# A change to a kernel

A Trainium2 kernel in raw Bass. Each change is traced through the code before it is run; then its result is given, and at the end why.

## The inputs

The reference program's inputs, by name, type and shape:

~~~text
L0_attn_hidden_states: float32 [4, 1024, 256]
L0_attn_q_w: float32 [256, 2048]
L0_attn_k_w: float32 [256, 2048]
L0_attn_v_w: float32 [256, 2048]
L0_attn_q_conv_w: float32 [2048, 4]
L0_attn_k_conv_w: float32 [2048, 4]
L0_attn_v_conv_w: float32 [2048, 4]
L0_attn_f_w1: float32 [256, 128]
L0_attn_f_w2: float32 [128, 2048]
L0_attn_b_w: float32 [256, 16]
L0_attn_A_log: float32 [16]
L0_attn_dt_bias: float32 [2048]
L0_attn_g_w1: float32 [256, 128]
L0_attn_g_w2: float32 [128, 2048]
L0_attn_g_b2: float32 [2048]
L0_attn_o_norm_w: float32 [128]
L0_attn_o_w: float32 [2048, 256]
L0_ffn_Wr: float32 [16, 256]
L0_ffn_bias: float32 [16]
L0_ffn_Wg: float32 [16, 256, 128]
L0_ffn_Wu: float32 [16, 256, 128]
L0_ffn_Wd: float32 [16, 128, 256]
L0_ffn_sWg: float32 [256, 128]
L0_ffn_sWu: float32 [256, 128]
L0_ffn_sWd: float32 [128, 256]
~~~

## The kernel

This version passes the check below. Parts that the changes do not touch are left out, as marked.

~~~python
from contextlib import ExitStack
import numpy as np
import concourse.bass as bass
from concourse import mybir
FP = mybir.dt.float32
U32 = mybir.dt.uint32
ALU = mybir.AluOpType
ACT = mybir.ActivationFunctionType
B, T, D = 4, 1024, 256
H, DK = 16, 128
P = 128
KT = D // P
NCH = T // P
TAPS = 4
HALO = TAPS - 1
W = P + HALO
LEVELS = 7
HALF = P // 2
PRIMED = 1
E = 16
I = 128
EPS_NORM, EPS_L2, EPS_TOPK, EPS_LN = 1e-5, 1e-6, 1e-9, 1e-5
def build(nc, a, out):
    ctx = ExitStack()
    with ctx:
        def sb(name, shape, dt=FP):
            return ctx.enter_context(nc.sbuf_tensor(name, shape, dt))
        def ps(name):
            return ctx.enter_context(nc.psum_tensor(name, [P, 512], FP))
        def sem(name):
            return ctx.enter_context(nc.semaphore(name))
        def sems(name, n):
            return [sem(f"{name}{k}") for k in range(n)]
        XT = KT * (NCH + 1) * B * W
        XF = NCH * B * P
        arena = sb("arena", [P, XT + 2 * XF])
        xT = arena[:, 0:XT].rearrange("p (k c b w) -> p k c b w", k=KT, c=NCH + 1, b=B)
# ... lines 38 to 42 left out
        ow = sb("ow", [P, H, D])
        wqkv = sb("wqkv", [P, 3, KT, DK])
# ... lines 45 to 52 left out
        ident = sb("ident", [P, P])
        ones = sb("ones", [P, 1])
# ... lines 55 to 57 left out
        qkd = sb("qkd", [P, 4, B, P])
        pre = sb("pre", [P, 2, B, P])
        sq = sb("sq", [P, 2, B, P])
        fsp = sb("fsp", [P, 4, B, P])
        FQ = sb("FQ", [P, 2, B, P])
        KR = sb("KR", [P, B, P])
        PB = sb("PB", [P, B * (P - 1)])
        NT = sb("NT", [P, LEVELS, B, P])
        XL = sb("XL", [P, LEVELS, B, P])
        TM = sb("TM", [P, B, P])
        TT = sb("TT", [P, B, P])
        AT = sb("AT", [P, B, P])
        R = sb("R", [P, B, P])
        U = sb("U", [P, B, P])
        KRt = sb("KRt", [P, B, P])
        S = sb("S", [P, B, P])
        gt = sb("gt", [P, B, P])
        G = sb("G", [P, B, P])
# ... lines 76 to 81 stand in the diff
        flatN = NT[:].rearrange("p l b n -> p (l b n)")
        flatZ = XL[:].rearrange("p l b n -> p (l b n)")
        xn = flatN[:, 0:1024].rearrange("p (b n) -> p b n", b=B)
# ... lines 85 to 88 left out
        hw = [qkd[:, s] for s in range(2)]
        hT = [qkd[:, 2 + s] for s in range(2)]
# ... lines 91 to 100 left out
        top, topi, topf = (AT[:, 2, 8 * B * x:8 * B * (x + 1)].rearrange("p (b n) -> p b n", b=B) for x in range(3))
# ... lines 102 to 105 left out
        wsel = AT[:, 1, 0:2 * B * E].rearrange("p (x b e) -> p x b e", x=2, b=B)
        wexp = sb("wexp", [P, E + 1, B])
        pj = ctx.enter_context(nc.psum_tensor("pj", [P, 2, 2, 512], FP))
        b4, b5, b6, b7 = ps("b4"), ps("b5"), ps("b6"), ps("b7")
        pair = [pj[:, n].rearrange("p a (x w) -> p (a x) w", x=2) for n in range(2)]
        xnat = pre[:].rearrange("p a b n -> p (a b n)").rearrange("p (b n) -> p b n", b=B)
# ... lines 112 to 118 stand in the diff
            v = ap.rearrange("p b (m two n) -> p b m two n", two=2, n=n)
            return v[:, :, :, 0, :], v[:, :, :, 1, :]
        def part(bank, lo, n):
            return bank[:, lo:lo + B * HALF].rearrange("p (b m n) -> p b m n", b=B, n=n)
        s_const = sem("s_const")
        s_chain = {k: sem(f"s_chain_{k}") for k in ("pool", "dve", "act")}
        s_ld = sem("s_ld")
        s_xin, s_xtr, s_xcp, s_xtc, s_xfm, s_xfc = (sem(n) for n in ("s_xin", "s_xtr", "s_xcp", "s_xtc", "s_xfm", "s_xfc"))
        s_bm, s_bc, s_apm = sem("s_bm"), sem("s_bc"), sem("s_apm")
        w_loaded = sems("w_loaded", 5)
        proj_done = sems("proj_done", 5)
        tap_done = sems("tap_done", 3)
        conv_step = sems("conv_step", 3)
# ... lines 132 to 143 stand in the diff
        lvl_upd = sem("lvl_upd")
# ... lines 145 to 151 stand in the diff
            sem(n) for n in ("g_done", "o2_done", "osum_mm", "ms_done", "ms_eps", "ms_pow", "r_ready", "out_mm", "acc_done"))
        m_w = sem("m_w")
        (m_x, m_y, m_st, m_ag, m_ep, m_rs, m_x1, m_tr, m_xT, m_lg, m_lb, m_mx, m_nm, m_ex, m_de, m_rc, m_pr, m_tp, m_ti, m_tf,
         m_ts, m_te, m_tr2, m_tw, m_s0, m_s1, m_we, m_seed, m_fin, m_s2, m_st2, m_ag2, m_ep2, m_rs2, m_yo, m_out) = (
            sem(n) for n in ("m_x m_y m_st m_ag m_ep m_rs m_x1 m_tr m_xT m_lg m_lb m_mx m_nm m_ex m_de m_rc m_pr m_tp m_ti m_tf "
                             "m_ts m_te m_tr2 m_tw m_s0 m_s1 m_we m_seed m_fin m_s2 m_st2 m_ag2 m_ep2 m_rs2 m_yo m_out").split())
        gu_mm, silu_e, h_e, ht_mm, ht_e, dn_mm = (sem(n) for n in ("gu_mm", "silu_e", "h_e", "ht_mm", "ht_e", "dn_mm"))
        def wait(eng, s, value):
# ... lines 160 to 167 stand in the diff
                with eng.Fori(0, NCH - 1) as c:
                    body(h * NCH + c, h, c, h, c + 1)
                body(h * NCH + (NCH - 1), h, NCH - 1, h + 1, 0)
        def bcast(ap, shape):
            return ap.to_broadcast(shape)
        block = ctx.enter_context(nc.Block())
# ... lines 174 to 180 stand in the diff
            for dst, src in (
                (convw[:, 0, 0:H], a["q_conv_w"].rearrange("(h p) t -> p h t", p=P)),
                (convw[:, 1, 0:H], a["k_conv_w"].rearrange("(h p) t -> p h t", p=P)),
# ... lines 184 to 188 left out
                (ow[:], a["o_w"].rearrange("(h p) n -> p h n", p=P)),
                (wrn, a["Wr"]),
                (R[:, 0:2], a["f_w1"].rearrange("(k p) n -> p k n", p=P)),
# ... lines 192 to 194 left out
            ):
                sp.dma_start(dst, src, allow_slow_non_contiguous=True).then_inc(s_ld, 16)
                n += 1
            def weights(h, prev):
                for x, name in enumerate(("q_w", "k_w", "v_w")):
                    wait(sp, proj_done[x], prev)
                    sp.dma_start(wqkv[:, x], a[name].rearrange("(k p) (h n) -> p k h n", p=P, n=DK)[:, :, h, :]
                                 ).then_inc(w_loaded[x], 16)
                for x, (dst, name) in enumerate(((wf2, "f_w2"), (wg2, "g_w2"))):
                    wait(sp, proj_done[3 + x], prev)
                    sp.dma_start(dst[:], a[name].rearrange("p (h n) -> p h n", n=DK)[:, h, :]).then_inc(w_loaded[3 + x], 16)
# ... lines 206 to 226 left out
            def store(g):
                sp.wait_ge(m_yo, (g + 1) * B)
                sp.dma_start(odst[:, g], yo).then_inc(m_out, 16)
# ... lines 230 to 234 left out
            sp.wait_ge(m_out, PRIMED + 16 * NCH)
        @block.gpsimd
        def _(pool):
# ... lines 238 to 250 left out
            link(nc.gpsimd.affine_select(out=ident[:], in_=ident[:], compare_op=ALU.not_equal, fill=1.0, base=0,
                                         pattern=[[-1, P]], channel_multiplier=1))
            for l in range(LEVELS):
                n = 1 << l
                m = HALF // n
                v = mask[:, l].rearrange("p (m n) -> p m n", n=n)
                link(nc.gpsimd.affine_select(out=v, in_=v, compare_op=ALU.is_ge, fill=0.0, base=0,
                                             pattern=[[-2 * n, m], [0, n]], channel_multiplier=1))
# ... lines 259 to 273 stand in the diff
                                        ).then_inc(inv_done, 1)
                pool.wait_ge(inv_done, j + 1)
                wait(pool, cur_done, j)
                nc.gpsimd.tensor_tensor(nxt[:, 0], sinv[:, 1], beta[:, h, c, :], ALU.mult).then_inc(nxt1, 1)
                nc.gpsimd.tensor_tensor(nxt[:, 3], sinv[:, 0], sinv[:, 0], ALU.mult)
                nc.gpsimd.tensor_copy(nxt[:, 2], sinv[:, 0])
                pool.wait_ge(nxt1, j + 1)
                nc.gpsimd.tensor_tensor(nxt[:, 1], nxt[:, 0], sinv[:, 1], ALU.mult).then_inc(nxt_done, 1)
            def stage_a_keep(j, h, c):
# ... lines 283 to 293 stand in the diff
            def blocks(l):
                if l == 0:
# ... lines 296 to 307 stand in the diff
                    if l:
                        pool.wait_ge(blk_done, upto(l - 1, i))
                    nc.gpsimd.tensor_tensor(blocks(l + 1), pl[:, :, 0], pl[:, :, 1], ALU.mult).then_inc(blk_done, 1)
                    pool.wait_ge(lvl_mm, upto(l, i))
                    if l == 0:
                        pool.wait_ge(init_done, i + 1)
                    else:
                        pool.wait_ge(lvl_upd, upto(l - 1, i))
                    kl, _ = halves(KR[:], n)
                    kl = kl.rearrange("p b m n -> p (b m) n")
                    nc.gpsimd.tensor_tensor(kl, kl, bcast(pl[:, :, 1:2], [P, B * HALF // n, n]), ALU.mult)
# ... lines 319 to 329 stand in the diff
                nc.gpsimd.tensor_tensor(rr[:, 2], rr[:, 1], cur[:, 2], ALU.mult).then_inc(r_ready, 1)
            over_quads(pool, prologue, body)
# ... lines 332 to 337 left out
        def _(act):
# ... lines 339 to 342 left out
            nc.scalar.activation(negA[:, 0:H], b4[:, 0:H], ACT.Exp).then_inc(s_chain["act"], 1)
            act.wait_ge(s_chain["act"], 1)
            nc.scalar.mul(negA[:, 0:H], negA[:, 0:H], -1.0).then_inc(s_chain["act"], 1)
            nc.scalar.copy(wrT[:], b4[:, 64:64 + KT * E].rearrange("p (k e) -> p k e", k=KT)).then_inc(s_chain["act"], 1)
            nc.scalar.mul(ow[:], ow[:], onw[:]).then_inc(s_chain["act"], 1)
            act.wait_ge(s_chain["act"], 4)
            with act.Fori(0, NCH) as c:
                act.wait_ge(s_xtr, c + 1)
                act.wait_ge(s_bm, PRIMED + c)
                nc.scalar.copy(xs, pj[:, 0].rearrange("p a n -> p (a n)")).then_inc(s_xcp, 1)
                act.wait_ge(s_xfm, c + 1)
                nc.scalar.copy(xf[:, c], b5[:])
                nc.scalar.copy(xg[:, c], b6[:]).then_inc(s_xfc, 1)
                act.wait_ge(s_bm, PRIMED + c + 1)
                nc.scalar.activation(beta[:, 0:H, c, :].rearrange("p h b -> p b h"),
                                     b7[:, 0:B * H].rearrange("p (b h) -> p b h", b=B), ACT.Sigmoid).then_inc(s_bc, 1)
            def tap(x, j, h):
                act.wait_ge(proj_done[x], j + 1)
                if x == 2:
                    act.wait_ge(silu_done[0], j + 1)
                elif x == 0:
                    wait(act, silu_done[2], j)
                else:
                    wait(act, silu_done[1], j)
                nc.scalar.activation(pre[:, x % 2], pair[x % 2][:, :, 0:P], ACT.Copy, scale=convw[:, x, h, 0:1]
                                     ).then_inc(tap_done[x], 1)
            def silu(x, j):
# ... lines 370 to 375 stand in the diff
                wait(act, sums_done, j)
                if x == 0:
                    wait(act, osum_mm, PRIMED + j - 1)
                nc.scalar.activation(sq[:, x], qkd[:, x], ACT.Square).then_inc(sq_done[x], 1)
            def f_start(j, h):
                act.wait_ge(proj_done[3], j + 1)
                wait(act, f_sum, j)
                f = quad(bank_f)
                nc.scalar.activation(fsp[:, 1], f, ACT.Abs, bias=dtb[:, bass.ds(h, 1)]).then_inc(f_abs, 1)
                nc.scalar.activation(fsp[:, 0], f, ACT.Relu, bias=dtb[:, bass.ds(h, 1)]).then_inc(f_relu, 1)
            def f_e(j):
                act.wait_ge(f_abs, j + 1)
# ... lines 388 to 393 stand in the diff
                wait(act, lvl_upd, upto(0, j - 1))
                wait(act, blk_done, upto(0, j - 1))
                nc.scalar.activation(qkd[:, 3], fsp[:, 3], ACT.Exp, scale=negA[:, bass.ds(h, 1)]).then_inc(d_exp, 1)
            def gate(j, h):
                act.wait_ge(proj_done[4], j + 1)
                wait(act, g_done, j)
                nc.scalar.activation(gt[:], quad(bank_g), ACT.Tanh, bias=gb2h[:, bass.ds(h, 1)], scale=0.5).then_inc(gate_done, 1)
            def prologue(j, h, c):
# ... lines 402 to 407 left out
                silu(0, j)
                square(0, j)
                tap(2, j, h)
                silu(1, j)
                square(1, j)
                silu(2, j)
# ... lines 414 to 445 stand in the diff
            over_quads(act, prologue, body)
            with act.Fori(0, NCH) as g:
                act.wait_ge(m_tr, g + 1)
                nc.scalar.copy(x1T, pj[:, 0].rearrange("p a n -> p (a n)").rearrange("p (k n) -> p k n", k=KT)).then_inc(m_xT, 1)
# ... lines 450 to 457 left out
                with act.Fori(0, E // 2) as e2:
                    for s in range(2):
# ... lines 460 to 464 left out
                        nc.scalar.copy(hT[s], quad(b4)).then_inc(ht_e, 1)
                act.wait_ge(ht_mm, PRIMED + n0 + E + 1)
                nc.scalar.copy(hT[0], quad(b4)).then_inc(ht_e, 1)
        @block.vector
        def _(dve):
            with dve.Fori(0, NCH) as c:
                dve.wait_ge(s_xcp, PRIMED + c + 1)
# ... lines 472 to 476 left out
            def conv(x, j, h, taps=range(1, TAPS)):
                src = pair[x % 2]
                for t in taps:
                    if t == 1:
                        dve.wait_ge(tap_done[x], j + 1)
                    else:
                        dve.wait_ge(conv_step[x], 2 * j + t - 1)
                    nc.vector.scalar_tensor_tensor(
                        pre[:, x % 2], src[:, :, t:t + P], convw[:, x, h, t:t + 1], pre[:, x % 2], ALU.mult, ALU.add
                    ).then_inc(conv_done[x] if t == HALO else conv_step[x], 1)
            def f_low(j):
# ... lines 488 to 496 stand in the diff
                f_low(j)
                conv(0, j, h)
# ... lines 499 to 504 stand in the diff
                    n = 1 << l
                    pp = quad(b4).rearrange("p b (x m n) -> p b x m n", x=2, n=n)
                    mk = bcast(mask[:, l].rearrange("p (m n) -> p m n", n=n).unsqueeze(1), [P, B, HALF // n, n])
                    dve.wait_ge(lvl_mm, upto(l, i))
                    if l == 0:
                        dve.wait_ge(at_init, i + 1)
                    else:
                        dve.wait_ge(qk_done, upto(l - 1, i))
                    _, right = halves(NT[:, l], n)
                    nc.vector.tensor_tensor(right, pp[:, :, 0], mk, ALU.mult).then_inc(kk_done, 1)
                    _, right = halves(AT[:], n)
                    nc.vector.copy_predicated(right, mk.bitcast(U32), pp[:, :, 1]).then_inc(qk_done, 1)
                def x_scale(l):
# ... lines 518 to 597 stand in the diff
                dve.wait_ge(lvl_upd, upto(6, i))
# ... lines 599 to 614 stand in the diff
                    if b % 2:
                        ins.then_inc(acc_done, 1)
# ... lines 617 to 620 left out
            def normed(src, dst, st, ag, ep, rs, done, g):
                for b in range(B):
                    nc.vector.bn_stats(stats[:, b], src[:, b]).then_inc(st, 1)
# ... lines 624 to 628 left out
                nc.vector.tensor_scalar(rstd[:], mv[:, :, 1], EPS_LN, None, ALU.add).then_inc(ep, 1)
# ... lines 630 to 633 left out
            with dve.Fori(0, NCH) as g:
                dve.wait_ge(m_x, 16 * (g + 1))
                dve.wait_ge(m_seed, PRIMED + g)
                dve.wait_ge(acc_done, PRIMED + 2 * H * NCH)
                nc.vector.tensor_tensor(x1[:], xn[:], acc[:, g], ALU.add).then_inc(m_y, 1)
# ... lines 639 to 641 left out
                nc.vector.tensor_tensor(logit, b4[:, 0:B * E].rearrange("p (b e) -> p b e", b=B),
                                        bcast(rbias[:].unsqueeze(1), [P, B, E]), ALU.add).then_inc(m_lb, 1)
# ... lines 644 to 646 left out
                nc.vector.tensor_scalar(nmax[:], nmax[:], -1.0, None, ALU.mult).then_inc(m_nm, 1)
# ... lines 648 to 650 left out
                nc.vector.tensor_tensor(logit, logit, bcast(den[:, 1].unsqueeze(2), [P, B, E]), ALU.mult).then_inc(m_pr, 1)
# ... lines 652 to 661 left out
                nc.vector.tensor_tensor(tsum[:], top[:, :, 0], top[:, :, 1], ALU.add).then_inc(m_ts, 1)
                dve.wait_ge(m_ts, g + 1)
                nc.vector.tensor_scalar(tsum[:], tsum[:], EPS_TOPK, None, ALU.add).then_inc(m_te, 1)
# ... lines 665 to 667 left out
                nc.vector.tensor_tensor(tw[:], top[:, :, 0:2], bcast(tsum[:].unsqueeze(2), [P, B, 2]), ALU.mult).then_inc(m_tw, 1)
                dve.wait_ge(m_tw, g + 1)
                dve.wait_ge(m_tf, g + 1)
                for x, s in ((0, m_s0), (1, m_s1)):
                    for b in range(B):
                        nc.vector.tensor_scalar(wsel[:, x, b], iot[:], topf[:, b, x:x + 1], tw[:, b, x:x + 1],
                                                ALU.is_equal, ALU.mult).then_inc(s, 1)
                dve.wait_ge(m_s0, B * (g + 1))
                dve.wait_ge(m_s1, B * (g + 1))
                nc.vector.tensor_tensor(wexp[:, 0:E].rearrange("p e b -> p b e"), wsel[:, 0], wsel[:, 1], ALU.add).then_inc(m_we, 1)
# ... lines 678 to 696 left out
                dve.wait_ge(m_out, PRIMED + 16 * g)
                for half in range(2):
                    ins = nc.vector.tensor_copy(yo[:, 2 * half:2 * half + 2].rearrange("p b n -> p (b n)"), (b5, b6)[half][:])
                ins.then_inc(m_s2, 1)
                dve.wait_ge(m_s2, PRIMED + g + 1)
                normed(yo, yo, m_st2, m_ag2, m_ep2, m_rs2, m_yo, g)
        @block.tensor
        def _(pe):
            def mm(o, l, r, start=True, stop=True, **kw):
                return nc.tensor.matmul(o, l, r, start=start, stop=stop, **kw)
# ... lines 707 to 713 left out
            with pe.Fori(0, NCH) as c:
                pe.wait_ge(s_xin, 16 * (c + 1))
                pe.wait_ge(s_xcp, PRIMED + c)
# ... lines 717 to 720 left out
                pe.wait_ge(s_xcp, PRIMED + c + 1)
                pe.wait_ge(s_xfc, PRIMED + c)
                for bank, w in ((b5, 0), (b6, 2)):
                    for k in range(KT):
                        ins = mm(bank[:], R[:, w + k], xs[:, k * 512:(k + 1) * 512], start=(k == 0), stop=(k == KT - 1))
                ins.then_inc(s_xfm, 1)
                pe.wait_ge(s_bc, PRIMED + c)
                pe.wait_ge(s_xtc, c + 1)
                for b in range(B):
                    for k in range(KT):
                        ins = mm(b7[:, b * H:(b + 1) * H], xs[:, k * 512 + b * P:k * 512 + (b + 1) * P], bw[:, k],
                                 start=(k == 0), stop=(k == KT - 1))
# ... lines 733 to 776 stand in the diff
                    n = 1 << l
# ... lines 778 to 784 stand in the diff
                    right = FQ[:].rearrange("p x b (m two n) -> p x b m two n", two=2, n=n)[:, :, :, :, 1, :]
                    for b in range(B):
                        ins = mm(quad(b4)[:, b], KR[:, b], right[:, :, b])
                    ins.then_inc(lvl_mm, 1)
                def x_(l):
# ... lines 790 to 800 stand in the diff
                    ins.then_inc(x_mm, 1)
# ... lines 802 to 821 stand in the diff
                        pe.wait_ge(x_done, upto(l, i))
                        _, right = halves(TT[:], 1 << l)
# ... lines 824 to 848 stand in the diff
                t_(2)
# ... lines 850 to 858 stand in the diff
                t_(4)
                proj(2, j, hn, cn, (0,))
                tt_(4)
                x_(5)
# ... lines 863 to 903 stand in the diff
            with pe.Fori(0, NCH) as g:
                pe.wait_ge(m_x1, B * (g + 1))
                for k in range(KT):
                    for b in range(B):
                        ins = nc.tensor.transpose(pj[:, 0, k, b * P:(b + 1) * P], x1[:, b, k * P:(k + 1) * P], ident[:])
                ins.then_inc(m_tr, 1)
                pe.wait_ge(m_s2, PRIMED + g)
                for half in range(2):
                    ins = mm((b5, b6)[half][:], ident[:], x1[:, 2 * half:2 * half + 2].rearrange("p b n -> p (b n)"),
                             start=True, stop=False, skip_group_check=True)
                ins.then_inc(m_seed, 1)
# ... lines 915 to 970 left out
~~~

## The check

Each version is built for the chip and then run in the instruction-level simulator with its race detector on. The run must end, and the outputs must be finite and agree with the reference within bounds. A version can fail by a data race, a semaphore race, a deadlock, NaN or inf, wrong values, a read of memory that it has not written, or a refusal by the build. The simulator fills memory that was never written with NaN and refuses most reads of bytes that still belong to an earlier tile. The race detector takes semaphore waits and drains, with what follows from them, as order. Queue order serves between TensorE's matmuls and transposes, except in the row-tile case below; on another engine it does not order a compute instruction's write after an earlier compute instruction's read, whatever the distance. It also counts as data races, when nothing orders them, two engines on one PSUM bank and 32-partition quadrant, reads included; two matmuls from different row tiles of one tiling mode into one bank and quadrant; and two Pool instructions in which different Q7 cores both read or both write the same 16 partitions, the cores being counted from each operand's start partition. A wait on an engine's compute instruction covers its earlier compute instructions. Most reads of SBUF or PSUM bytes last written under another tensor's name are refused, padding included.

## Change 1, to the kernel above

~~~diff
--- before.py
+++ after.py
@@ -76,6 +76,7 @@
         onesrow, alog = KRt[0:1, 0], KRt[0:1, 1, 0:H]
         nxt = sb("nxt", [P, 4, B])
         cur = sb("cur", [P, 4, B])
+        qk = sb("qk", [P, B])
         ssum = sb("ssum", [P, 2, B])
         sinv = sb("sinv", [P, 2, B])
         rr = sb("rr", [P, 3, B])
@@ -112,7 +113,8 @@
         xs = fsp[:, 0:2].rearrange("p a b n -> p (a b n)")
         gu = pair
         bank_f, bank_g = pj[:, 1, 0], pj[:, 1, 1]
-        sums_qk = pj[:, 0, 0, 0:2 * B].rearrange("p (x b) -> p x b", x=2)
+        sums_qk = bank_f[:, 0:3 * B].rearrange("p (x b) -> p x b", x=3)
+        sums_o = bank_f[:, 3 * B:4 * B]
         def quad(bank):
             return bank[:, 0:512].rearrange("p (b n) -> p b n", b=B)
         def halves(ap, n):
@@ -132,12 +134,14 @@
         conv_done = sems("conv_done", 3)
         silu_done = sems("silu_done", 3)
         sq_done = sems("sq_done", 2)
+        qk_prod = sem("qk_prod")
         sums_done, sums_read, inv_done, nxt1, nxt_done, cur_done = (
             sem(n) for n in ("sums_done", "sums_read", "inv_done", "nxt1", "nxt_done", "cur_done"))
+        cur_beta = sem("cur_beta")
         f_abs, f_relu, f_exp, f_ln, f_w1, f_sub, f_add, f_sum, d_exp, d_done, gate_done = (
             sem(n) for n in ("f_abs", "f_relu", "f_exp", "f_ln", "f_w1", "f_sub", "f_add", "f_sum", "d_exp", "d_done", "gate_done"))
-        init_done, tt_init, diag_done, vt_done, at_init, vp_done = (
-            sem(n) for n in ("init_done", "tt_init", "diag_done", "vt_done", "at_init", "vp_done"))
+        init_done, tm_init, tt_init, vt_done, at_init, vp_done = (
+            sem(n) for n in ("init_done", "tm_init", "tt_init", "vt_done", "at_init", "vp_done"))
         x_mm, x_done, t_mm, t_add, kr_init = (sem(n) for n in ("x_mm", "x_done", "t_mm", "t_add", "kr_init"))
         lvl_mm = sem("lvl_mm")
         blk_done = sem("blk_done")
@@ -145,7 +149,7 @@
         kk_done = sem("kk_done")
         qk_done = sem("qk_done")
         tt_mm = sem("tt_mm")
-        tt_ready = sem("tt_ready")
+        tt_copied = sem("tt_copied")
         krt_mm, krt_done, y_mm, r_done, u_mm, u_done, o_mm, s_mm, s_done = (
             sem(n) for n in ("krt_mm", "krt_done", "y_mm", "r_done", "u_mm", "u_done", "o_mm", "s_mm", "s_done"))
         g_done, o2_done, osum_mm, ms_done, ms_eps, ms_pow, r_ready, out_mm, acc_done = (
@@ -160,8 +164,8 @@
             if isinstance(value, int) and value <= 0:
                 return
             eng.wait_ge(s, value)
-        def upto(l, i, first=0, last=LEVELS - 1):
-            return i * (last - first + 1) + (l - first + 1)
+        def upto(l, i, levels=LEVELS):
+            return i * levels + (l + 1)
         def over_quads(eng, stage_a, body):
             stage_a(0, 0, 0)
             with eng.Fori(0, H) as h:
@@ -174,7 +178,7 @@
         names = ("q", "k", "v")
         @block.sync
         def _(sp):
-            for s in (o_mm, r_ready, acc_done, s_done, o2_done, osum_mm, s_bm, s_xcp, s_xfc, s_bc, m_seed, m_s2, m_out,
+            for s in (o_mm, r_ready, acc_done, s_done, o2_done, osum_mm, ms_done, s_bm, s_xcp, s_xfc, s_bc, m_seed, m_s2, m_out,
                       h_e, ht_e, ht_mm):
                 sp.sem_inc(s, PRIMED)
             n = 0
@@ -259,15 +263,17 @@
                 link(nc.gpsimd.affine_select(out=v, in_=v, compare_op=ALU.is_ge, fill=0.0, base=n - 1,
                                              pattern=[[2 * n, m], [0, n]], channel_multiplier=-1))
             nc.gpsimd.memset(acc[:], 0.0).then_inc(s_const, 1)
-            def stage_a(j, h, c):
-                pool.wait_ge(f_w1, j + 1)
-                nc.gpsimd.tensor_tensor(fsp[:, 3], fsp[:, 1], fsp[:, 3], ALU.subtract).then_inc(f_sub, 1)
+            def softplus_add(j):
                 pool.wait_ge(f_relu, j + 1)
                 pool.wait_ge(f_sub, j + 1)
                 nc.gpsimd.tensor_tensor(fsp[:, 3], fsp[:, 3], fsp[:, 0], ALU.add).then_inc(f_add, 1)
+            def softplus_sum(j):
                 pool.wait_ge(f_add, j + 1)
                 pool.wait_ge(f_ln, j + 1)
                 nc.gpsimd.tensor_tensor(fsp[:, 3], fsp[:, 3], fsp[:, 2], ALU.add).then_inc(f_sum, 1)
+            def stage_a_prod(j):
+                pool.wait_ge(silu_done[1], j + 1)
+                nc.gpsimd.tensor_tensor(fsp[:, 2], qkd[:, 0], qkd[:, 1], ALU.mult).then_inc(qk_prod, 1)
             def stage_a_cols(j, h, c):
                 pool.wait_ge(sums_read, j + 1)
                 nc.gpsimd.tensor_tensor(sinv[:], ssum[:], mhalf[:, 0:2 * B].rearrange("p (x b) -> p x b", x=2), ALU.pow
@@ -283,11 +289,20 @@
                 pool.wait_ge(d_exp, j + 1)
                 nc.gpsimd.tensor_tensor(qkd[:, 3, :, 0], qkd[:, 3, :, 0], bcast(keep[:, bass.ds(c, 1)], [P, B]), ALU.mult
                                         ).then_inc(d_done, 1)
+            def init(j):
+                pool.wait_ge(silu_done[1], j + 1)
+                pool.wait_ge(d_done, j + 1)
+                pool.wait_ge(o_mm, PRIMED + j)
+                nc.gpsimd.tensor_tensor(FQ[:, 0], qkd[:, 1], qkd[:, 3], ALU.mult)
+                nc.gpsimd.tensor_tensor(FQ[:, 1], qkd[:, 0], qkd[:, 3], ALU.mult).then_inc(init_done, 1)
             def prologue(j, h, c):
                 pool.wait_ge(s_bc, PRIMED + NCH)
-                stage_a(j, h, c)
+                softplus_add(j)
+                softplus_sum(j)
                 stage_a_keep(j, h, c)
+                stage_a_prod(j)
                 stage_a_cols(j, h, c)
+                init(j)
             off = [0]
             for l in range(LEVELS):
                 off.append(off[-1] + B * (HALF >> l))
@@ -296,12 +311,6 @@
                     return qkd[:, 3].rearrange("p b n -> p (b n)")
                 return PB[:, off[l - 1]:off[l]]
             def body(i, h, c, hn, cn):
-                pool.wait_ge(silu_done[1], i + 1)
-                pool.wait_ge(o_mm, PRIMED + i)
-                pool.wait_ge(d_done, i + 1)
-                nc.gpsimd.tensor_tensor(FQ[:, 0], qkd[:, 1], qkd[:, 3], ALU.mult)
-                pool.wait_ge(silu_done[0], i + 1)
-                nc.gpsimd.tensor_tensor(FQ[:, 1], qkd[:, 0], qkd[:, 3], ALU.mult).then_inc(init_done, 1)
                 for l in range(LEVELS):
                     n = 1 << l
                     pl = blocks(l).rearrange("p (m two) -> p m two", two=2)
@@ -319,11 +328,15 @@
                     fr = FQ[:].rearrange("p x b (m two n) -> p x (b m) two n", two=2, n=n)[:, :, :, 1, :]
                     nc.gpsimd.tensor_tensor(fr, fr, bcast(pl[:, :, 0:1].unsqueeze(1), [P, 2, B * HALF // n, n]), ALU.mult
                                             ).then_inc(lvl_upd, 1)
-                    if l == 1:
-                        stage_a(i + 1, hn, cn)
+                    if l == 2:
+                        softplus_add(i + 1)
                     if l == 3:
+                        softplus_sum(i + 1)
+                    if l == 5:
                         stage_a_keep(i + 1, hn, cn)
+                stage_a_prod(i + 1)
                 stage_a_cols(i + 1, hn, cn)
+                init(i + 1)
                 pool.wait_ge(ms_eps, i + 1)
                 nc.gpsimd.tensor_tensor(rr[:, 1], rr[:, 0], mhalf[:, 0:B], ALU.pow).then_inc(ms_pow, 1)
                 pool.wait_ge(ms_pow, i + 1)
@@ -370,6 +383,7 @@
                 act.wait_ge(conv_done[x], j + 1)
                 wait(act, init_done, j)
                 wait(act, vt_done, j)
+                wait(act, qk_prod, j)
                 nc.scalar.activation(qkd[:, x], pre[:, x % 2], ACT.Silu).then_inc(silu_done[x], 1)
             def square(x, j):
                 act.wait_ge(silu_done[x], j + 1)
@@ -388,6 +402,7 @@
                 nc.scalar.activation(fsp[:, 1], fsp[:, 1], ACT.Exp, scale=-1.0).then_inc(f_exp, 1)
             def f_l(j):
                 act.wait_ge(f_exp, j + 1)
+                wait(act, sums_done, j)
                 nc.scalar.activation(fsp[:, 2], fsp[:, 1], ACT.Ln, bias=1.0).then_inc(f_ln, 1)
             def f_d(j, h):
                 act.wait_ge(f_sum, j + 1)
@@ -414,32 +429,23 @@
                 gate(j, h)
             def body(i, h, c, hn, cn):
                 j = i + 1
-                def tt(l):
-                    act.wait_ge(tt_mm, upto(l, i))
-                    nc.scalar.copy(TT[:], quad(b7)).then_inc(tt_ready, 1)
                 f_start(j, hn)
-                tt(0)
                 f_e(j)
-                tt(1)
                 f_l(j)
                 tap(0, j, hn)
-                tt(2)
                 f_d(j, hn)
-                tt(3)
                 tap(1, j, hn)
                 silu(0, j)
-                tt(4)
                 square(0, j)
-                tt(5)
                 silu(1, j)
                 square(1, j)
                 tap(2, j, hn)
                 act.wait_ge(krt_mm, i + 1)
                 nc.scalar.copy(KRt[:], quad(b4)).then_inc(krt_done, 1)
-                silu(2, j)
                 act.wait_ge(u_mm, i + 1)
                 nc.scalar.copy(U[:], quad(b5)).then_inc(u_done, 1)
-                act.wait_ge(g_done, i + 1)
+                silu(2, j)
+                act.wait_ge(o_mm, PRIMED + i + 1)
                 act.wait_ge(sums_done, j + 1)
                 nc.scalar.activation(sq[:, 0], quad(b6), ACT.Square).then_inc(o2_done, 1)
                 gate(j, hn)
@@ -488,9 +494,12 @@
                 dve.wait_ge(f_exp, j + 1)
                 wait(dve, d_exp, j)
                 nc.vector.tensor_scalar(fsp[:, 3], fsp[:, 1], 1.0, 1.0, ALU.add, ALU.subtract).then_inc(f_w1, 1)
+                dve.wait_ge(f_w1, j + 1)
+                nc.vector.tensor_tensor(fsp[:, 3], fsp[:, 1], fsp[:, 3], ALU.subtract).then_inc(f_sub, 1)
             def sums(j):
                 dve.wait_ge(sums_done, j + 1)
                 wait(dve, nxt_done, j)
+                nc.vector.tensor_copy(qk[:], sums_qk[:, 2])
                 nc.vector.tensor_scalar(ssum[:, 1], sums_qk[:, 1], EPS_L2, None, ALU.add)
                 nc.vector.tensor_scalar(ssum[:, 0], sums_qk[:, 0], EPS_L2, float(DK), ALU.add, ALU.mult).then_inc(sums_read, 1)
             def prologue(j, h, c):
@@ -499,6 +508,29 @@
                 conv(1, j, h)
                 conv(2, j, h)
                 sums(j)
+                init_k(j)
+                init_t(j)
+                init_cols(j)
+                init_rest(j)
+            def init_k(j):
+                dve.wait_ge(silu_done[1], j + 1)
+                wait(dve, krt_mm, j)
+                nc.vector.tensor_copy(KR[:], qkd[:, 1]).then_inc(kr_init, 1)
+                nc.vector.tensor_copy(TM[:], bcast(ident[:].unsqueeze(1), [P, B, P])).then_inc(tm_init, 1)
+            def init_t(j):
+                wait(dve, u_mm, j)
+                nc.vector.tensor_copy(TT[:], bcast(ident[:].unsqueeze(1), [P, B, P])).then_inc(tt_init, 1)
+            def init_cols(j):
+                dve.wait_ge(nxt_done, j + 1)
+                nc.vector.tensor_copy(cur[:, 0], nxt[:, 0])
+                nc.vector.tensor_scalar(cur[:, 1], nxt[:, 1], -1.0, None, ALU.mult).then_inc(cur_beta, 1)
+            def init_rest(j):
+                dve.wait_ge(vt_done, j + 1)
+                dve.wait_ge(cur_beta, j + 1)
+                nc.vector.tensor_tensor(R[:], quad(b7), bcast(cur[:, 0].unsqueeze(2), [P, B, P]), ALU.mult).then_inc(vp_done, 1)
+                dve.wait_ge(sums_read, j + 1)
+                nc.vector.tensor_tensor(AT[:], bcast(ident[:].unsqueeze(1), [P, B, P]), bcast(qk[:].unsqueeze(2), [P, B, P]),
+                                        ALU.mult).then_inc(at_init, 1)
             def body(i, h, c, hn, cn):
                 j = i + 1
                 def level(l):
@@ -518,80 +550,81 @@
                     n = 1 << l
                     dve.wait_ge(x_mm, upto(l, i))
                     left, _ = halves(XL[:, l], n)
-                    src = halves(quad(b5), n)[0] if l == 0 else part(b5, 0, n)
-                    nc.vector.tensor_tensor(left, src,
+                    x = halves(quad(b5), n)[0] if l == 0 else part(b5, 0, n)
+                    nc.vector.tensor_tensor(left, x,
                                             bcast(cur[:, 1].unsqueeze(2).unsqueeze(3), [P, B, HALF // n, n]),
                                             ALU.mult).then_inc(x_done, 1)
                 def add_t(l):
                     n = 1 << l
                     left, _ = halves(TM[:], n)
                     if l == 0:
+                        dve.wait_ge(tm_init, i + 1)
                         dve.wait_ge(x_done, upto(0, i))
-                        dve.wait_ge(tt_init, i + 1)
                         new, _ = halves(XL[:, 0], n)
                     else:
-                        dve.wait_ge(t_mm, upto(l, i, 1, LEVELS - 2))
-                        dve.wait_ge(t_add, upto(l - 1, i, 0, LEVELS - 2))
+                        dve.wait_ge(t_mm, i * (LEVELS - 2) + l)
+                        dve.wait_ge(t_add, upto(l - 1, i, LEVELS - 1))
                         new = part(b6, 0, n)
                     nc.vector.tensor_tensor(left, left, new, ALU.add).then_inc(t_add, 1)
-                def add_tt():
-                    dve.wait_ge(tt_mm, upto(6, i))
-                    dve.wait_ge(tt_ready, upto(5, i))
-                    _, right = halves(TT[:], HALF)
-                    nc.vector.tensor_tensor(right, right, part(b7, 0, HALF), ALU.add).then_inc(tt_ready, 1)
-                dve.wait_ge(o_mm, PRIMED + i)
-                dve.wait_ge(silu_done[1], i + 1)
-                nc.vector.tensor_copy(KR[:], qkd[:, 1]).then_inc(kr_init, 1)
-                nc.vector.tensor_copy(TM[:], bcast(ident[:].unsqueeze(1), [P, B, P])).then_inc(tt_init, 1)
+                def copy_tt(l):
+                    n = 1 << l
+                    dve.wait_ge(tt_mm, upto(l, i))
+                    if l == 0:
+                        dve.wait_ge(tt_init, i + 1)
+                    else:
+                        dve.wait_ge(tt_copied, upto(l - 1, i))
+                    _, right = halves(TT[:], n)
+                    if l < LEVELS - 1:
+                        _, new = halves(quad(b7), n)
+                        nc.vector.tensor_copy(right, new).then_inc(tt_copied, 1)
+                    else:
+                        nc.vector.tensor_tensor(right, right, part(b7, 0, n), ALU.add).then_inc(tt_copied, 1)
                 dve.wait_ge(nxt_done, i + 1)
                 dve.wait_ge(r_ready, PRIMED + i)
-                nc.vector.tensor_copy(cur[:, 0], nxt[:, 0])
-                nc.vector.tensor_scalar(cur[:, 1], nxt[:, 1], -1.0, None, ALU.mult)
                 nc.vector.tensor_scalar(cur[:, 2], nxt[:, 2], 0.5, None, ALU.mult)
                 nc.vector.tensor_scalar(cur[:, 3], nxt[:, 3], 1.0 / DK, None, ALU.mult).then_inc(cur_done, 1)
-                dve.wait_ge(diag_done, i + 1)
-                nc.vector.tensor_tensor(AT[:], quad(b7), bcast(ident[:].unsqueeze(1), [P, B, P]), ALU.mult).then_inc(at_init, 1)
-                dve.wait_ge(vt_done, i + 1)
-                dve.wait_ge(cur_done, i + 1)
-                nc.vector.tensor_tensor(R[:], quad(b5), bcast(cur[:, 0].unsqueeze(2), [P, B, P]), ALU.mult).then_inc(vp_done, 1)
                 level(0)
-                level(1)
                 x_scale(0)
                 add_t(0)
+                level(1)
+                copy_tt(0)
+                x_scale(1)
+                level(2)
+                add_t(1)
                 f_low(j)
-                x_scale(1)
-                add_t(1)
-                level(2)
-                conv(0, j, hn, (1,))
+                copy_tt(1)
                 x_scale(2)
                 level(3)
                 add_t(2)
-                conv(0, j, hn, (2,))
+                conv(0, j, hn, (1, 2))
+                copy_tt(2)
                 x_scale(3)
+                level(4)
+                add_t(3)
                 conv(0, j, hn, (3,))
-                add_t(3)
-                level(4)
-                conv(1, j, hn, (1,))
+                copy_tt(3)
                 x_scale(4)
                 level(5)
                 add_t(4)
-                conv(1, j, hn, (2,))
+                conv(1, j, hn, (1, 2))
+                copy_tt(4)
                 x_scale(5)
                 level(6)
                 add_t(5)
                 conv(1, j, hn, (3,))
+                copy_tt(5)
                 x_scale(6)
-                conv(2, j, hn, (1,))
-                add_tt()
-                conv(2, j, hn, (2,))
                 dve.wait_ge(y_mm, i + 1)
                 dve.wait_ge(vp_done, i + 1)
                 for b in range(B):
                     ins = nc.vector.scalar_tensor_tensor(R[:, b], quad(b4)[:, b], cur[:, 1, b:b + 1], R[:, b], ALU.mult, ALU.add)
                 ins.then_inc(r_done, 1)
-                conv(2, j, hn, (3,))
+                copy_tt(6)
                 sums(j)
-                dve.wait_ge(o_mm, PRIMED + i + 1)
+                conv(2, j, hn)
+                init_k(j)
+                init_t(j)
+                dve.wait_ge(o2_done, PRIMED + i + 1)
                 dve.wait_ge(gate_done, i + 1)
                 nc.vector.scalar_tensor_tensor(G[:], gt[:], 1.0, quad(b6), ALU.add, ALU.mult).then_inc(g_done, 1)
                 dve.wait_ge(s_mm, i + 1)
@@ -599,16 +632,19 @@
                 dve.wait_ge(blk_done, upto(6, i))
                 p128 = PB[:, B * (P - 2):B * (P - 1)]
                 for b in range(B):
-                    ins = nc.vector.scalar_tensor_tensor(S[:, b], S[:, b], p128[:, b:b + 1], quad(b7)[:, b], ALU.mult, ALU.add)
+                    ins = nc.vector.scalar_tensor_tensor(S[:, b], S[:, b], p128[:, b:b + 1], quad(b4)[:, b], ALU.mult, ALU.add)
                 ins.then_inc(s_done, 1)
+                init_cols(j)
                 dve.wait_ge(osum_mm, PRIMED + i + 1)
-                nc.vector.tensor_tensor(rr[:, 0], b5[:, 0:B], cur[:, 3], ALU.mult).then_inc(ms_done, 1)
-                dve.wait_ge(ms_done, i + 1)
+                dve.wait_ge(cur_done, i + 1)
+                nc.vector.tensor_tensor(rr[:, 0], sums_o, cur[:, 3], ALU.mult).then_inc(ms_done, 1)
+                dve.wait_ge(ms_done, PRIMED + i + 1)
                 nc.vector.tensor_scalar(rr[:, 0], rr[:, 0], EPS_NORM, None, ALU.add).then_inc(ms_eps, 1)
+                init_rest(j)
                 dve.wait_ge(out_mm, i + 1)
                 dve.wait_ge(r_ready, PRIMED + i + 1)
                 for b in range(B):
-                    bank = (b4, b6)[b // 2]
+                    bank = (b5, b6)[b // 2]
                     o = acc[:, c, b, :]
                     ins = nc.vector.scalar_tensor_tensor(o, bank[:, (b % 2) * D:(b % 2 + 1) * D], rr[:, 2, b:b + 1], o,
                                                          ALU.mult, ALU.add)
@@ -733,44 +769,52 @@
                 ins.then_inc(s_bm, 1)
             pe.wait_ge(s_bc, PRIMED + NCH)
             pe.wait_ge(s_chain["act"], 4)
-            def proj(x, j, h, c, part_of=(0, 1)):
-                pe.wait_ge(w_loaded[x], 16 * h + 16)
-                if 0 not in part_of:
-                    pass
-                elif x == 0:
-                    wait(pe, sums_read, j)
-                elif x == 1:
-                    pe.wait_ge(f_relu, j + 1)
-                elif x == 2:
-                    pe.wait_ge(conv_done[0], j + 1)
-                for half in part_of:
+            def proj(x, j, h, c, pairs=(0, 1)):
+                if 0 in pairs:
+                    pe.wait_ge(w_loaded[x], 16 * h + 16)
+                    if x == 0:
+                        wait(pe, conv_done[2], j)
+                    elif x == 1:
+                        pe.wait_ge(f_relu, j + 1)
+                        wait(pe, gate_done, j)
+                    elif x == 2:
+                        pe.wait_ge(conv_done[0], j + 1)
+                for two in pairs:
                     for k in range(KT):
-                        ins = mm(pair[x % 2][:, 2 * half:2 * half + 2, 0:W], wqkv[:, x, k], xT[:, k, c, 2 * half:2 * half + 2, :],
+                        ins = mm(pair[x % 2][:, 2 * two:2 * two + 2, 0:W], wqkv[:, x, k], xT[:, k, c, 2 * two:2 * two + 2, :],
                                  start=(k == 0), stop=(k == KT - 1))
-                if 1 in part_of:
+                if 1 in pairs:
                     ins.then_inc(proj_done[x], 1)
             def proj_f(j, h, c):
                 pe.wait_ge(w_loaded[3], 16 * h + 16)
-                wait(pe, gate_done, j)
+                wait(pe, ms_done, PRIMED + j - 1)
                 mm(bank_f, wf2[:], xf[:, c]).then_inc(proj_done[3], 1)
             def proj_g(j, h, c):
                 pe.wait_ge(w_loaded[4], 16 * h + 16)
                 pe.wait_ge(conv_done[1], j + 1)
                 mm(bank_g, wg2[:], xg[:, c]).then_inc(proj_done[4], 1)
-            def sums(j):
-                pe.wait_ge(conv_done[2], j + 1)
-                for x in range(2):
-                    pe.wait_ge(sq_done[x], j + 1)
-                    for b in range(B):
-                        ins = mm(sums_qk[:, x, b:b + 1], sq[:, x, b], ones[:])
-                ins.then_inc(sums_done, 1)
+            def sums(x, j):
+                src, there = ((sq[:, 0], sq_done[0]), (sq[:, 1], sq_done[1]), (fsp[:, 2], qk_prod))[x]
+                pe.wait_ge(conv_done[1], j + 1)
+                pe.wait_ge(there, j + 1)
+                for b in range(B):
+                    ins = mm(sums_qk[:, x, b:b + 1], src[:, b], ones[:])
+                if x == 2:
+                    ins.then_inc(sums_done, 1)
+            def v_turned(j):
+                pe.wait_ge(silu_done[2], j + 1)
+                for b in range(B):
+                    ins = nc.tensor.transpose(quad(b7)[:, b], qkd[:, 2, b], ident[:])
+                ins.then_inc(vt_done, 1)
             def prologue(j, h, c):
                 proj_f(j, h, c)
                 proj(0, j, h, c)
                 proj(1, j, h, c)
                 proj(2, j, h, c)
                 proj_g(j, h, c)
-                sums(j)
+                for x in range(3):
+                    sums(x, j)
+                v_turned(j)
             def body(i, h, c, hn, cn):
                 j = i + 1
                 def level(l):
@@ -778,7 +822,7 @@
                     if l == 0:
                         pe.wait_ge(init_done, i + 1)
                         pe.wait_ge(kr_init, i + 1)
-                        pe.wait_ge(acc_done, PRIMED + 2 * i)
+                        pe.wait_ge(s_done, PRIMED + i)
                     else:
                         pe.wait_ge(lvl_upd, upto(l - 1, i))
                         pe.wait_ge(qk_done, upto(l - 1, i))
@@ -790,11 +834,11 @@
                     n = 1 << l
                     pe.wait_ge(kk_done, upto(l, i))
                     if l == 0:
-                        pe.wait_ge(vp_done, i + 1)
+                        pe.wait_ge(acc_done, PRIMED + 2 * i)
                         for b in range(B):
                             ins = nc.tensor.transpose(quad(b5)[:, b], NT[:, 0, b], ident[:])
                     else:
-                        pe.wait_ge(t_add, upto(l - 1, i, 0, LEVELS - 2))
+                        pe.wait_ge(t_add, upto(l - 1, i, LEVELS - 1))
                         left, _ = halves(TM[:], n)
                         for b in range(B):
                             ins = mm(part(b5, 0, n)[:, b], NT[:, l, b], left[:, b])
@@ -802,20 +846,18 @@
                 def t_(l):
                     n = 1 << l
                     pe.wait_ge(x_done, upto(l, i))
-                    if l == 1:
-                        pe.wait_ge(acc_done, PRIMED + 2 * i)
-                    pe.wait_ge(tt_ready, upto(l - 1, i))
+                    pe.wait_ge(tt_copied, upto(l - 1, i))
                     left, _ = halves(XL[:, l], n)
                     for b in range(B):
                         ins = mm(part(b6, 0, n)[:, b], TT[:, b], left[:, b])
                     ins.then_inc(t_mm, 1)
                 def tt_(l):
                     if l == 0:
-                        pe.wait_ge(at_init, i + 1)
+                        pe.wait_ge(vp_done, i + 1)
                     else:
-                        pe.wait_ge(tt_ready, upto(l - 1, i))
+                        pe.wait_ge(tt_copied, upto(l - 1, i))
                     if l < LEVELS - 1:
-                        pe.wait_ge(t_add, upto(l, i, 0, LEVELS - 2))
+                        pe.wait_ge(t_add, upto(l, i, LEVELS - 1))
                         for b in range(B):
                             ins = nc.tensor.transpose(quad(b7)[:, b], TM[:, b], ident[:])
                     else:
@@ -824,25 +866,16 @@
                         for b in range(B):
                             ins = mm(part(b7, 0, 1 << l)[:, b], XL[:, l, b], right[:, b])
                     ins.then_inc(tt_mm, 1)
-                pe.wait_ge(s_done, PRIMED + i)
-                pe.wait_ge(silu_done[2], i + 1)
-                for b in range(B):
-                    ins = mm(quad(b7)[:, b], qkd[:, 1, b], qkd[:, 0, b])
-                ins.then_inc(diag_done, 1)
-                pe.wait_ge(r_ready, PRIMED + i)
-                for b in range(B):
-                    ins = nc.tensor.transpose(quad(b5)[:, b], qkd[:, 2, b], ident[:])
-                ins.then_inc(vt_done, 1)
                 level(0)
                 proj_f(j, hn, cn)
+                proj(0, j, hn, cn, (0,))
+                x_(0)
                 level(1)
-                x_(0)
-                proj(0, j, hn, cn, (0,))
                 tt_(0)
                 x_(1)
+                level(2)
+                t_(1)
                 proj(0, j, hn, cn, (1,))
-                t_(1)
-                level(2)
                 tt_(1)
                 x_(2)
                 level(3)
@@ -850,9 +883,9 @@
                 proj(1, j, hn, cn, (0,))
                 tt_(2)
                 x_(3)
+                level(4)
+                t_(3)
                 proj(1, j, hn, cn, (1,))
-                t_(3)
-                level(4)
                 tt_(3)
                 x_(4)
                 level(5)
@@ -863,41 +896,45 @@
                 level(6)
                 t_(5)
                 proj(2, j, hn, cn, (1,))
+                pe.wait_ge(lvl_upd, upto(6, i))
+                pe.wait_ge(qk_done, upto(6, i))
+                for b in range(B):
+                    ins = nc.tensor.transpose(quad(b4)[:, b], KR[:, b], ident[:])
+                ins.then_inc(krt_mm, 1)
                 tt_(5)
                 x_(6)
-                pe.wait_ge(lvl_upd, upto(6, i))
-                pe.wait_ge(qk_done, upto(6, i))
-                for b in range(B):
-                    ins = nc.tensor.transpose(quad(b4)[:, b], KR[:, b], ident[:])
-                ins.then_inc(krt_mm, 1)
-                tt_(6)
+                sums(0, j)
+                proj_g(j, hn, cn)
                 pe.wait_ge(krt_done, i + 1)
                 for b in range(B):
                     ins = mm(quad(b4)[:, b], FQ[:, 0, b], S[:, b])
                 ins.then_inc(y_mm, 1)
-                sums(j)
-                pe.wait_ge(tt_ready, upto(6, i))
+                sums(1, j)
+                tt_(6)
+                sums(2, j)
+                pe.wait_ge(tt_copied, upto(6, i))
                 pe.wait_ge(r_done, i + 1)
                 for b in range(B):
                     ins = mm(quad(b5)[:, b], TT[:, b], R[:, b])
                 ins.then_inc(u_mm, 1)
                 for b in range(B):
                     mm(quad(b6)[:, b], S[:, b], FQ[:, 1, b], start=(b == 0), stop=False, skip_group_check=True)
-                proj_g(j, hn, cn)
                 pe.wait_ge(u_done, i + 1)
                 for b in range(B):
                     ins = mm(quad(b6)[:, b], U[:, b], AT[:, b], start=False, stop=(b == B - 1), skip_group_check=True)
                 ins.then_inc(o_mm, 1)
                 for b in range(B):
-                    ins = mm(quad(b7)[:, b], KRt[:, b], U[:, b])
+                    ins = mm(quad(b4)[:, b], KRt[:, b], U[:, b])
                 ins.then_inc(s_mm, 1)
+                v_turned(j)
                 pe.wait_ge(o2_done, PRIMED + i + 1)
-                for b in range(B):
-                    ins = mm(b5[:, b:b + 1], sq[:, 0, b], ones[:])
+                pe.wait_ge(sums_read, j + 1)
+                for b in range(B):
+                    ins = mm(sums_o[:, b:b + 1], sq[:, 0, b], ones[:])
                 ins.then_inc(osum_mm, 1)
                 pe.wait_ge(g_done, i + 1)
                 for b in range(B):
-                    ins = mm((b4, b6)[b // 2][:, (b % 2) * D:(b % 2 + 1) * D], G[:, b], ow[:, h, :])
+                    ins = mm((b5, b6)[b // 2][:, (b % 2) * D:(b % 2 + 1) * D], G[:, b], ow[:, h, :])
                 ins.then_inc(out_mm, 1)
             over_quads(pe, prologue, body)
             pe.wait_ge(m_w, 16 * 10)
~~~

### Trace

1. Hunks in order.
- `qk` [P,4] is a new SBUF tensor.
- `sums_qk` moves to `bank_f` columns 0:12, and `sums_o` takes columns 12:16.
- New semaphores are `qk_prod`, `cur_beta` and `tm_init`. `diag_done` goes, `tt_ready` becomes `tt_copied`, and `ms_done` is primed.
- `upto` is simplified.
- Pool: `stage_a` is split, `stage_a_prod` writes q·k into `fsp[:,2]`, and `init` (the FQ writes) moves one trip early.
- Act: `silu` waits `qk_prod`, `f_l` waits `sums_done`, the TT copies go, and the b6 square waits `o_mm`.
- DVE: it gains the subtract, the `qk` copy, four `init_*` routines and `copy_tt`. S reads b4, and `acc` reads b5/b6.
- PE: new waits in `proj` and `proj_f`, a three-part `sums`, `v_turned` into b7, no diag matmul, and the tail changes banks.

2. Counts. Old `upto(l,i,1,5)` is 5i+l, the same as `i*(LEVELS-2)+l`. `upto(l,i,6)` is 6i+l+1 as before. `tt_copied` rises 7 per trip: trip 0 reaches 7, trip 127 reaches 896. `proj_f(j)` waits `ms_done >= PRIMED+j-1`: skipped for j=0, 1 (the priming) for j=1, 128 (trip 126's increment) for j=128. The DVE's own wait is PRIMED+i+1, which is 2 on trip 0. Each value has one increment that can meet it.

3. `bank_f`, with four users per trip. Can two engines meet there?
- `proj(1)` waits `f_relu`, after Act's reads.
- `sums(x,j)` waits `conv_done[1] >= j+1`, which follows `tap(1)` and the DVE conv reads.
- DVE `sums` waits `sums_done`, incremented on the last matmul of x=2.
- The `sums_o` matmuls wait `sums_read >= j+1`.
- The DVE read of `sums_o` waits `osum_mm`, and the next `proj_f` waits `ms_done`.
- On trip 0 only the priming guards `proj_f(1)`, but `level(0)` before it waits `kr_init >= 1`, which DVE increments after prologue `sums(0)`.

The single-column matmuls use `start=True`. The Trainium skill, "PSUM — Partial Sum Buffer", states that this clears written-bits and not data, so neighbouring columns survive. No collision arises.

4. `bank_g` and pair[0]. `gate(j-1)` reads `bank_g`, and `proj(1,j)` now waits `gate_done >= j`. `proj_g` waits `conv_done[1]`. `proj(0,j)` waits `conv_done[2] >= j`, the last reader of pair[0]. Both close.

5. b4. The KR transpose waits `qk_done` of level 6. The y matmul waits `krt_done`. The s matmul follows `pe.wait_ge(r_done, i+1)`, the DVE's last read of y. The next `level(0)` waits `s_done >= PRIMED+i`, which also orders the PE reads of S after the update.

6. b5 and b6. `x_(0)` waits `acc_done >= PRIMED+2i`, and `t_(1)` comes later on PE, so its removed wait is covered. `x_(l)` waits `t_add` of l-1, issued after `x_scale(l-1)`. `t_(l)` waits `x_done(l)`, and `x_scale(l)` follows `add_t(l-1)` in the new DVE order. The u matmul follows `tt_(6)`'s wait on `x_done(6)`. Do Act and DVE read b6 together? Act squares after `o_mm`, and DVE forms G after `o2_done >= PRIMED+i+1`, so the reads are serial. The out matmuls follow `u_done` and `g_done`.

7. b7. `tt_(l)` waits `tt_copied(l-1)`. `v_turned(j)` follows `pe.wait_ge(tt_copied, upto(6,i))`. `init_rest` waits `vt_done`, and `tt_(0)` waits `vp_done >= i+1`. The prologue's `v_turned` follows the `s_bc` wait.

8. `fsp`. Pool writes `fsp[:,2]` in `stage_a_prod` after its own read in `softplus_sum`; queue order would not serve. The chain is `f_sum`, then `f_d`'s wait, then `d_exp`, then the wait in `stage_a_keep`, which precedes `stage_a_prod`. The next `f_l` waits `sums_done >= j`, past the PE read. The DVE subtract waits `f_w1`. Its read of `fsp[:,1]` precedes the next `f_start` through `f_sub`, `f_add` and `f_sum`.

9. `qkd` and FQ. `silu` waits `init_done`, `vt_done` and `qk_prod` at j. The DVE read of `qkd[:,1]` in `init_k(j-1)` is covered by `conv_done[1] >= j+1`, a later DVE instruction. `silu_done[1]` covers `silu(0)`, so the removed Pool wait is not missed. `init(j)` waits `o_mm >= PRIMED+j`, trip i's increment, which follows the PE reads of FQ and the PE wait on `lvl_upd(6)`. Its `d_done` wait orders the level-0 read of `qkd[:,3]`.

10. Early DVE writes.
- KR waits `krt_mm >= j`.
- TM: `x_(6)` and `tt_(5)` now come after the KR transpose, so `krt_mm` does not cover their reads. `x_scale(6)` has already waited `x_mm(6)`, which does.
- TT waits `u_mm >= j`, which also covers R and the `r_done` read of `cur[:,1]` before `init_cols`.
- `cur[:,0]`: its reader's `vp_done` was waited earlier in the trip.
- AT follows `o2_done`, hence `o_mm`.
- `qk` is read after `sums_read` and rewritten after `at_init` was waited in `level(0)`.
- `nxt(j)` waits `cur_done >= j`, issued after `init_cols(j-1)`.
- `cur[:,3]` is read after `cur_done >= i+1`.

11. Deadlock. Does any Pool stage block a level that its own producer needs?
- `softplus_add` after l=2 needs `f_low`, which needs `f_exp` and, of the levels, only `level(2)` and `t_(1)`.
- `stage_a_keep` after l=5 needs `f_d`, behind `tap(0)`, whose projection follows `t_(1)`.
- PE `sums(0)` needs `conv(1,(3,))`, behind `add_t(5)` and `t_(5)`, already issued.
- `krt_done` is behind `tap(2)`, whose projection precedes the transpose.
- `sums(2)` needs `qk_prod`, issued after Pool's l=6.
- DVE runs `r_done`, `copy_tt(6)`, `sums`, `conv(2)`, then waits `u_mm`, which needs only the first two.
- `v_turned` needs `silu(2)`, behind `u_done` and `conv_done[2]`.
- `init_cols` needs `nxt_done`, which Pool issues before it waits `o_mm` and `ms_eps`.

No cycle forms. Act's prologue order (lines 402 to 407) is left out.

12. Values. Column sums of q·k over dk equal the diagonal of kᵀq that the old mask kept, so AT starts the same. `add_t(l)` changes left-half columns of TM at right-half rows, since NT is written and masked in right halves. In the transpose those entries lie in right-half columns, which `copy_tt` copies onto a TT seeded with the identity. TT therefore equals the old full copy.

13. Legality and space. Pool touches SBUF only, from partition 0. Each DVE instruction has at most one PSUM input, and `qk` is written before its first read. `qk` holds 16 bytes per partition; the total cannot be formed from the printed lines.

14. Last trip, j=128. The extra inits read data that the stage already produced. `init_rest(128)` precedes the last `acc_done`, and Pool's `init(128)` precedes `r_ready`, which that accumulation waits. The later phase reuses AT and `qkd` behind `acc_done >= PRIMED+2*H*NCH`. The sync-side waits in lines 206 to 226 are left out.

15. No printed line leaves an access unordered, a wait ambiguous or a value changed. The riskiest new access is `proj_f(1)` writing `bank_f` on trip 0 with only the primed `ms_done`, closed by `pe.wait_ge(kr_init, i + 1)`. Next is the TM reset, closed by `dve.wait_ge(x_mm, upto(l, i))` at l=6. The version is expected to pass, with a race through omitted lines as the remaining risk.

Verdict before the run: it passes the check (chance of passing: 82 in 100).

### Result

The version passed the check.

## Why change 1 passed

A near version failed with a data race:

~~~text
PsumBankConflict: PSUM bank conflict (core 0): DVE READ(b6) and the earlier Activation READ(b6) both use PSUM bank 6, partitions 0-31, and nothing orders them: the earlier instruction is Activation instruction #67 and engine DVE is only synchronized with Activation instructions through #65.
Prior Instruction I-678 : ACT Activation wait:S[sums_done]>=R[Activation_tmp_598] out=[dt.float32@sq_set:[[1024, 128], [1, 512]]] in=[dt.float32@b6_set:[[512, 128], [1, 512]], 0, 1, 0] func=ActivationFunctionType.Square  update:S[o2_done]++1
[cut]
~~~

From that version to this one (the hunks that bear on the fault; 6 others are left out):

~~~diff
--- before.py
+++ after.py
@@ -621,10 +621,9 @@
                 ins.then_inc(r_done, 1)
                 copy_tt(6)
+                sums(j)
                 conv(2, j, hn)
-                sums(j)
                 init_k(j)
                 init_t(j)
-                init_cols(j)
-                dve.wait_ge(o_mm, PRIMED + i + 1)
+                dve.wait_ge(o2_done, PRIMED + i + 1)
                 dve.wait_ge(gate_done, i + 1)
                 nc.vector.scalar_tensor_tensor(G[:], gt[:], 1.0, quad(b6), ALU.add, ALU.mult).then_inc(g_done, 1)
~~~

The tightest place is bank b6 after `o_mm`. The change moved Act's `Square` of `quad(b6)` from a wait on `g_done` to `act.wait_ge(o_mm, PRIMED + i + 1)`, so `g_done` no longer separates it from the DVE instruction that forms `G` from `quad(b6)`. In the kernel before the change, that `g_done` wait put Act behind DVE.

The near version left `dve.wait_ge(o_mm, PRIMED + i + 1)` before the `G` line, so both readers were released by one increment. Its message shows this: a DVE read of b6 unordered against I-678, the `Square` that writes `sq` and increments `o2_done`. The message as printed does not name the DVE instruction; it is likely the `G` line, since the `acc` read of b6 comes after `osum_mm`, which follows `o2_done`.

This version has `dve.wait_ge(o2_done, PRIMED + i + 1)`: value 2 on trip 0, met only by that trip's `Square`. DVE then reads b6 after Act has finished, and `o_mm` is covered through Act's wait.

The rule, from the check and from the Trainium skill, "PSUM — Partial Sum Buffer": two engines on one bank and quadrant collide, reads against reads included. Message and page agree. Behaviour on the chip: not run.

The trace in hindsight. Step 6 decided it: it asked whether Act and DVE read b6 together and closed the question with the wait `o2_done >= PRIMED+i+1`, the line whose absence failed the near version. Step 15 ranked `proj_f(1)` on `bank_f` and the `TM` reset as riskiest and did not list the b6 read pair. Steps 11 and 14 rested in part on left-out lines (Act's prologue order, the sync-side waits), and step 13 could not form the SBUF total. The result settles these for the build and the simulator: the space fits, no deadlock, no race reported.

To carry over. When a change drops or moves the wait that put one PSUM reader behind another, list every engine that touches that bank; a ScalarE read and a VectorE read of one bank and quadrant that wait only on the same matmul semaphore are unordered, and something must order one after the other, here DVE's wait on the completion of Act's `Square`.
